# A change to a kernel

A Trainium2 kernel in Tile for eight cores. Each change is traced through the code before it is run; then its result is given, and at the end why.

## The inputs

From the reference program:

~~~python
kernel_name = 'mk_seq_postln_d1_jaxref_r4_db6922'
~~~

The reference program's inputs, by name, type and shape, before any split over the cores:

~~~text
L0_attn_x: bfloat16 [4, 1024, 256]
L0_attn_W_DQ: bfloat16 [256, 64]
L0_attn_W_UQ: bfloat16 [64, 256]
L0_attn_W_QR: bfloat16 [64, 128]
L0_attn_W_DKV: bfloat16 [256, 64]
L0_attn_W_UK: bfloat16 [64, 256]
L0_attn_W_UV: bfloat16 [64, 256]
L0_attn_W_KR: bfloat16 [256, 8]
L0_attn_W_O: bfloat16 [256, 256]
L0_ffn_Wg: bfloat16 [256, 8]
L0_ffn_W1: bfloat16 [8, 256, 512]
L0_ffn_b1: bfloat16 [8, 512]
L0_ffn_W2: bfloat16 [8, 512, 256]
L0_ffn_b2: bfloat16 [8, 256]
~~~

## The kernel

This version passes the check below.

~~~python
import math
import ml_dtypes
import numpy as np
from concourse import bass, mybir
BF = mybir.dt.bfloat16
F32 = mybir.dt.float32
ACTF = mybir.ActivationFunctionType
ALU = mybir.AluOpType
S, D, H, E, F = 1024, 256, 16, 8, 512
NQ = S // 2
EPS = 1e-5
CSC = 1.0 / math.sqrt(24.0)
def input_shard_spec():
    return {"L0_attn_x": (("core_a", "core_b"), None, None)}
def _tables():
    bf = ml_dtypes.bfloat16
    inv = np.repeat(10000.0 ** (-np.arange(0, 8, 2) / 8.0), 2)
    place, krp = np.zeros((128, 4, 128)), np.zeros((128, 128))
    for d in range(8):
        for h in range(H):
            place[h * 8 + d, h // 4, 32 * (h % 4) + 16 + d] = 1.0
        for j in range(4):
            krp[d, 32 * j + 16 + d] = krp[8 + d, 32 * j + 16 + d] = 1.0
    cst = np.concatenate([np.eye(128), place.reshape(128, -1), krp], 1)
    p = np.arange(128)[:, None]
    i = np.arange(64)[None, :]
    tabs = []
    for par in range(2):
        m = np.where(p < 64, i >= p, (i >= p - 64) if par else (i > p - 64)).astype(float)
        cols = [m]
        for c in range(4):
            il = np.arange(64)
            tok = []
            for r in range(2):
                kb = 2 * c + r
                tok += [2 * (64 * kb + il) + par, 2 * (64 * kb + il) + 1 - par]
            ang = np.concatenate(tok)[None] * inv[:, None]
            kt = np.zeros((128, 256))
            kt[0:8], kt[8:16] = np.cos(ang), np.sin(ang)
            aq = (2 * (128 * c + np.arange(128)) + par)[None] * np.tile(inv, 16)[:, None]
            cols += [kt, np.cos(aq), np.sin(aq)]
        tabs.append(np.concatenate(cols, 1))
    return cst.astype(bf), np.stack(tabs).astype(bf)
LAT = {"PE": 200.0, "ACT": 170.0, "DVE": 155.0, "POOL": 160.0, "SP": 1900.0, "IN": 0.0}
class Buf:
    def __init__(self, cls, shape, dtype, name):
        self.cls, self.shape, self.dtype, self.name = (cls,) if isinstance(cls, str) else cls, shape, dtype, name
        self.ops, self.slot, self.tile, self.left = [], None, None, 0
    def __getitem__(self, k):
        return self.tile[k]
class Plan:
    def __init__(self, slots, pools, start):
        self.start, self.slots, self.pools = start, slots, pools
        self.ops, self.lw, self.rd = [], {}, {}
    def buf(self, cls, shape, dtype, name):
        return Buf(cls, shape, dtype, name)
    def op(self, key, alts, r=(), w=(), at=0.0, until=math.inf):
        o = dict(key=key, alts=alts, at=at, until=until, deps=set(), bufs=[], done=None, i=len(self.ops))
        for x in r:
            o["deps"] |= {(p, 1) for p in self.lw.get(x, ())}
        for x in w:
            o["deps"] |= {(p, 1) for p in self.lw.get(x, ())} | {(p, 0) for p in self.rd.get(x, ())}
        for x in w:
            self.lw[x], self.rd[x] = [o["i"]], []
        for x in r:
            self.rd.setdefault(x, []).append(o["i"])
        for x in list(r) + list(w):
            if isinstance(x, Buf) and x not in o["bufs"]:
                o["bufs"].append(x)
                x.left += 1
        self.ops.append(o)
        return o["i"]
    def run(self):
        engs = ("PE", "ACT", "DVE", "POOL", "SP", "IN")
        free = {e: self.start.get(e, 0.0) for e in engs}
        slot_at = {c: [0.0] * n for c, n in self.slots.items()}
        todo = sorted(self.ops, key=lambda o: (o["key"], o["i"]))
        ops, order, t = self.ops, [], 0.0
        def ready(o, eng):
            v = o["at"]
            for p, raw in o["deps"]:
                q = ops[p]
                if q["done"] is None:
                    return None
                v = max(v, q["done"] + (LAT[q["eng"]] if q["eng"] != eng else (130.0 if raw and eng in ("DVE", "ACT", "POOL") else 0.0)))
            for b in o["bufs"]:
                if b.slot is None:
                    v = max(v, min(min(slot_at[c]) for c in b.cls))
            return v
        while todo:
            nxt, placed = math.inf, False
            for o in [o for o in todo if o["until"] <= t]:
                todo.remove(o)
                for b in o["bufs"]:
                    b.left -= 1
                    if b.left == 0 and b.slot is not None:
                        slot_at[b.slot[0]][b.slot[1]] = t
            for o in todo:
                if any(ops[p]["done"] is None for p, _ in o["deps"]):
                    continue
                best = None
                for eng, ns, fn in o["alts"]:
                    v = max(ready(o, eng), free[eng])
                    if v <= t:
                        best = (eng, ns, fn)
                        break
                    nxt = min(nxt, v)
                if best is None:
                    continue
                eng, ns, fn = best
                for b in o["bufs"]:
                    if b.slot is None:
                        b.slot = min(((c, s) for c in b.cls for s in range(len(slot_at[c]))), key=lambda cs: slot_at[cs[0]][cs[1]])
                        slot_at[b.slot[0]][b.slot[1]] = math.inf
                o["eng"], o["start"], o["done"], o["fn"] = eng, t, t + ns, fn
                free[eng] = t + ns
                for b in o["bufs"]:
                    b.left -= 1
                    if b.left == 0:
                        slot_at[b.slot[0]][b.slot[1]] = t + ns + LAT[eng]
                order.append(o)
                todo.remove(o)
                placed = True
                break
            if not placed:
                if nxt is math.inf:
                    raise RuntimeError("no schedule: %s" % todo[0]["key"])
                t = nxt
        self.end = max(o["done"] for o in order)
        for o in order:
            for b in o["bufs"]:
                if b.tile is None:
                    b.tile = self.pools[b.slot[0]].tile(b.shape, b.dtype, tag="%s%d" % b.slot, bufs=1, name=b.name)
            o["fn"]()
def mm(n):
    return max(26.0, n * 0.513 + 2.5)
def act(n):
    return 50 + 0.833 * n
def dv(n, rate=1):
    return (62 + n / rate) / 0.96
def kernel(tc, ins, outs):
    nc = tc.nc
    out = outs[0]
    cst_np, tab_np = _tables()
    cst_d = nc.inline_tensor(cst_np, name="kcst")
    tab_d = nc.inline_tensor(tab_np, name="ktab")
    pid = nc.sync.partition_id()
    par = pid % 2
    x = ins["L0_attn_x"]
    ET = mybir.EngineType
    V_, A_, G_, T_ = nc.vector, nc.scalar, nc.gpsimd, nc.tensor
    with (
        tc.sbuf_pool(name="w", bufs=1) as wp,
        tc.sbuf_pool(name="work", bufs=2) as kp,
        tc.psum_pool(name="ps", bufs=1) as ps_,
        tc.manual_schedule(engines={ET.PE, ET.Activation, ET.DVE, ET.Pool, ET.SP}),
    ):
        def W(shape, name, dt=BF):
            return wp.tile(shape, dt, name=name)
        xo, xh = W([128, 4, D], "xo"), W([128, 4, D], "xh")
        xv = x[0, :, :].rearrange("(t p two) d -> two p t d", two=2, p=128)
        tab = W([128, tab_np.shape[2]], "tab")
        mask = tab[:, 0:64]
        def ld_x(a, b):
            nc.sync.dma_start(out=xo[:, a:b], in_=xv[bass.ds(par, 1), :, a:b, :])
            nc.sync.dma_start(out=xh[:, a:b], in_=xv[bass.ds(1 - par, 1), :, a:b, :])
        ld_x(0, 1)
        nc.sync.dma_start(out=tab[:, 0:576], in_=tab_d[bass.ds(par, 1), :, 0:576])
        cst = W([128, cst_np.shape[1]], "cst")
        ident = cst[:, 0:128]
        placeq = [cst[:, 128 + 128 * g : 256 + 128 * g] for g in range(4)]
        placek = cst[:, 640:768]
        wdq = W([128, 2, 128], "wdq")
        wkv = W([128, 2, 128], "wkv")
        wuv = W([128, 256], "wuv")
        wq = W([128, H, 32], "wq")
        wqr = W([128, 2, 128], "wqr")
        wk = W([128, H, 32], "wk")
        nc.scalar.dma_start(out=cst[:, 0:128], in_=cst_d[:, 0:128])
        zt = W([128, 512], "zt")
        V_.memset(zt[:], 0.0)
        V_.memset(wdq[:, :, 64:128], 0.0)
        V_.memset(wkv[:, :, 0:64], 0.0)
        V_.memset(wqr[64:128], 0.0)
        V_.memset(wq[:], 0.0)
        V_.memset(wk[:], 0.0)
        nc.scalar.dma_start(out=wdq[:, :, 0:64], in_=ins["L0_attn_W_DQ"][:, :].rearrange("(k p) n -> p k n", p=128))
        nc.scalar.dma_start(out=wkv[:, :, 64:128], in_=ins["L0_attn_W_DKV"][:, :].rearrange("(k p) n -> p k n", p=128))
        nc.gpsimd.dma_start(out=wkv[:, :, 0:8], in_=ins["L0_attn_W_KR"][:, :].rearrange("(k p) n -> p k n", p=128))
        nc.gpsimd.dma_start(out=wqr[0:64, 0, :], in_=ins["L0_attn_W_QR"][:, :])
        nc.gpsimd.dma_start(out=wq[0:64, :, 0:16], in_=ins["L0_attn_W_UQ"][:, :].rearrange("c (h d) -> c h d", d=16))
        nc.gpsimd.dma_start(out=wk[64:128, :, 0:16], in_=ins["L0_attn_W_UK"][:, :].rearrange("c (h d) -> c h d", d=16))
        nc.scalar.dma_start(out=cst[:, 128:], in_=cst_d[:, 128:])
        nc.scalar.dma_start(out=wuv[64:128, :], in_=ins["L0_attn_W_UV"][:, :])
        QT = [W([128, 4, 128], "QT%d" % t) for t in range(4)]
        KT = [W([128, 4, 256], "KT%d" % c) for c in range(4)]
        V = [W([128, 2, H, 17], "V%d" % c) for c in range(4)]
        G_.memset(wuv[0:64, :], 0.0)
        fixed = {"PZ": [W([128, 2, 512], "PZ%d" % i) for i in range(6)], "csK": [W([128, 256], "csK%d" % i) for i in range(2)]}
        for i in range(2):
            V_.memset(fixed["csK"][i][0:64], 0.0)
        for c in range(4):
            G_.memset(V[c][:, :, :, 16:17], 1.0)
        for i in range(6):
            G_.memset(fixed["PZ"][i][:, :, 0:64], 0.0)
            if i < 4:
                G_.memset(fixed["PZ"][i][:, :, 256:320], 0.0)
        wo = W([128, 2, D], "wo")
        wg = W([128, 2, E], "wg")
        b1r = W([32, 128], "b1r")
        b2s = W([128, D], "b2s")
        w1 = [W([128, 2, 2, F], "w1_%d" % i) for i in range(4)]
        w2 = [W([128, 2, 4, D], "w2_%d" % i) for i in range(4)]
        ld_x(1, 2)
        nc.sync.dma_start(out=tab[:, 576:], in_=tab_d[bass.ds(par, 1), :, 576:])
        ld_x(2, 4)
        nc.sync.dma_start(out=wo[:], in_=ins["L0_attn_W_O"][:, :].rearrange("(k p) n -> p k n", p=128))
        nc.sync.dma_start(out=wg[:], in_=ins["L0_ffn_Wg"][:, :].rearrange("(k p) n -> p k n", p=128))
        nc.sync.dma_start(out=b1r[:], in_=ins["L0_ffn_b1"][:, :].rearrange("e (t p) -> (e t) p", p=128))
        G_.memset(b2s[:], 0.0)
        nc.sync.dma_start(out=b2s[0:8, :], in_=ins["L0_ffn_b2"][:, :])
        for i in range(4):
            e = 2 * i
            nc.sync.dma_start(out=w1[i][:], in_=ins["L0_ffn_W1"][e : e + 2, :, :].rearrange("e (k p) f -> p e k f", p=128))
            nc.sync.dma_start(out=w2[i][:], in_=ins["L0_ffn_W2"][e : e + 2, :, :].rearrange("e (k p) f -> p e k f", p=128))
        iota8 = W([128, 8], "iota8", F32)
        for e in range(E):
            G_.memset(iota8[:, e : e + 1], float(e))
        nhalf = W([128, 1], "nhalf", F32)
        G_.memset(nhalf[:], -0.5)
        pbp = [W([128, 128], "pbp%d" % t) for t in range(4)]
        for t in range(4):
            G_.memset(pbp[t][:], 0.0)
        slots = {"xsc": 2, "xP": 2, "xPT": 2, "PZ": 6, "csK": 2, "S": 1, "O": 1, "Y": 1, "M": 2}
        for nm, n in (("P", 8), ("xT", 2), ("csQ", 2), ("r1", 2), ("rk", 2), ("rq", 2), ("hs", 6)):
            slots[nm] = n
        for nm, n in (("at", 2), ("aT", 2), ("sml", 8), ("pT", 2)):
            slots[nm] = n
        class Fixed:
            def tile(self, shape, dtype, tag, bufs, name):
                return fixed[tag[:-1]][int(tag[-1])]
        pools = {c: (ps_ if c in ("S", "O", "Y", "M") else Fixed() if c in fixed else kp) for c in slots}
        slots["ix"] = 2
        pools["ix"] = kp
        cur = [Plan(slots, pools, {"POOL": 6500.0, "DVE": 2200.0, "ACT": 3600.0})]
        def op(*a, **k):
            return cur[0].op(*a, **k)
        def buf(*a):
            return cur[0].buf(*a)
        def pe(key, ns, fn, r=(), w=(), at=0.0):
            return op(key, [("PE", ns, fn)], r, w, at)
        def dve(key, ns, fn, r=(), w=(), at=0.0):
            return op(key, [("DVE", ns, fn)], r, w, at)
        def land(name, ns):
            op(-1, [("IN", 0.0, lambda: None)], (), [name], at=ns)
        for nm, ns in (("id", 3600), ("wdq", 4300), ("x0", 4800), ("wkv", 4700), ("wqr", 4600), ("tab0", 5600), ("wq", 5400), ("wk", 6200)):
            land(nm, ns)
        for nm, ns in (("place", 6000), ("wuv", 6000), ("x1", 7200), ("tab1", 8500), ("x2", 9500), ("x3", 9500), ("wo", 10500), ("wg", 10500)):
            land(nm, ns)
        for nm, ns in (("b1r", 11000), ("b2", 11500)):
            land(nm, ns)
        for i in range(4):
            land("w1_%d" % i, 14000 + 3200 * i)
            land("w2_%d" % i, 15600 + 3200 * i)
        wu = buf("Y", [128, 512], F32, "wu")
        for i in range(9):
            pe(-1000, 427, lambda: T_.matmul(wu[:], zt[:, 0:128], zt[:], start=True, stop=True), [], [wu], at=700)
        for i in range(120):
            op(
                1e9,
                [("PE", mm(256), lambda: T_.matmul(wu[:, 0:256], zt[:, 0:128], zt[:, 0:256], start=True, stop=True))],
                [],
                [wu],
                until=17000.0,
            )
        def rot_q():
            V_.tensor_scalar_mul(wqr[0:64, 1, 0::2], wqr[0:64, 0, 1::2], -1.0)
            V_.tensor_copy(wqr[0:64, 1, 1::2], wqr[0:64, 0, 0::2])
        def rot_k():
            V_.tensor_scalar_mul(wkv[:, :, 8:16:2], wkv[:, :, 1:8:2], -1.0)
            V_.tensor_copy(wkv[:, :, 9:16:2], wkv[:, :, 0:8:2])
        def place_k():
            V_.tensor_copy(
                wk[0:16].rearrange("c (g j) d -> c g (j d)", g=4), placek[0:16].unsqueeze(1).to_broadcast([16, 4, 128])
            )
        dve(-1, 160, rot_k, ["wkv"], ["wkv"])
        dve(-1, 160, rot_q, ["wqr"], ["wqr"])
        dve(-1, 200, place_k, ["wk", "place"], ["wk"])
        base = [0, 2, 6, 12, 20]
        def copy_op(key, n, o, i, r, w, first="DVE"):
            alts = [("DVE", dv(n), lambda: V_.tensor_copy(o(), i())), ("ACT", act(n), lambda: A_.copy(o(), i()))]
            op(key, alts if first == "DVE" else alts[::-1], r, w)
        def chunk(c):
            key = 10 * (base[c] - 7) if c else -100
            tb = tab[:, 64 + 512 * c : 64 + 512 * c + 512]
            tk = "tab0" if c == 0 else "tab1"
            xT = [buf("xT", [128, 2, 2, 64], BF, "xT%d" % k) for k in range(2)]
            for k in range(2):
                tp = buf("M", [128, 2, 128], BF, "tp")
                def tr(k=k, tp=tp):
                    for hf, src in ((0, xo), (1, xh)):
                        T_.transpose(tp[:, hf, :], src[:, c, k * 128 : (k + 1) * 128], ident)
                pe(key, 2 * mm(128), tr, ["x%d" % c, "id"], [tp])
                copy_op(
                    key,
                    256,
                    lambda k=k: xT[k][:].rearrange("p r h i -> p h r i"),
                    lambda tp=tp: tp[:].rearrange("p h (r i) -> p h r i", i=64),
                    [tp],
                    [xT[k]],
                )
            def xf(k):
                return xT[k][:].rearrange("p r h i -> p (r h i)")
            cp = buf("M", [128, 256], F32, "cp")
            def f_c():
                for k in range(2):
                    T_.matmul(cp[:], wkv[:, k, :], xf(k), start=k == 0, stop=k == 1)
            pe(key, 2 * mm(256), f_c, [xT[0], xT[1], "wkv"], [cp])
            qc = buf("M", [128, 128], F32, "qc")
            def f_qc():
                for k in range(2):
                    T_.matmul(qc[:].rearrange("p (r i) -> p r i", i=64), wdq[:, k, :], xT[k][:, :, 0, :], start=k == 0, stop=k == 1)
            pe(key, 2 * mm(128), f_qc, [xT[0], xT[1], "wdq"], [qc])
            csK = buf("csK", [128, 256], BF, "csK")
            dve(key, dv(256), lambda: V_.tensor_mul(csK[0:16], cp[0:16], tb[0:16, 0:256]), [cp, tk], [csK])
            copy_op(key, 256, lambda: csK[64:128], lambda: cp[64:128], [cp], ["csk%d" % c, csK], "ACT")
            csQ = buf("csQ", [128, 128], BF, "csQ")
            copy_op(key, 128, lambda: csQ[:], lambda: qc[:], [qc], [csQ])
            qp = buf("M", [128, 2, 128], F32, "qp")
            def f_qr():
                for i in range(2):
                    T_.matmul(qp[:, i], wqr[:, i, :], csQ[:], start=True, stop=True)
            pe(key, 2 * mm(128), f_qr, [csQ, "wqr"], [qp])
            r1 = buf("r1", [128, 2, 128], BF, "r1")
            rq = buf("rq", [128, 128], BF, "rq")
            dve(key, dv(256), lambda: V_.tensor_mul(r1[:], qp[:], tb[:, 256:512].rearrange("p (a b) -> p a b", a=2)), [qp, tk], [r1])
            dve(key, dv(128, 2), lambda: V_.tensor_add(rq[:], r1[:, 0], r1[:, 1]), [r1], [rq])
            for gp in range(2):
                kq = key + gp
                qg = buf("M", [128, 2, 128], F32, "qg")
                def f_q(gp=gp, qg=qg):
                    for i in range(2):
                        g = 2 * gp + i
                        T_.matmul(qg[:, i], wq[:, 4 * g : 4 * g + 4, :].rearrange("c h d -> c (h d)"), csQ[:], start=True, stop=False)
                        T_.matmul(qg[:, i], placeq[g], rq[:], start=False, stop=True)
                pe(kq, 4 * mm(128), f_q, [csQ, rq, "wq", "place"], [qg])
                copy_op(kq, 256, lambda gp=gp: QT[c][:, 2 * gp : 2 * gp + 2, :], lambda qg=qg: qg[:], [qg], ["QT%d.%d" % (c, gp)], "ACT")
                kp_ = buf("M", [128, 2, 256], F32, "kps")
                def f_k(gp=gp, kp_=kp_):
                    for i in range(2):
                        g = 2 * gp + i
                        T_.matmul(kp_[:, i], wk[:, 4 * g : 4 * g + 4, :].rearrange("c h d -> c (h d)"), csK[:], start=True, stop=True)
                pe(kq, 2 * mm(256), f_k, [csK, "wk"], [kp_])
                copy_op(kq, 512, lambda gp=gp: KT[c][:, 2 * gp : 2 * gp + 2, :], lambda kp_=kp_: kp_[:], [kp_], ["KT%d.%d" % (c, gp)])
            vps = buf("M", [128, 2, 256], F32, "vps")
            def f_v():
                for r in range(2):
                    T_.matmul(vps[:, r], csK[:, 128 * r : 128 * r + 128], wuv[:], start=True, stop=True)
            pe(key + 2, 2 * mm(256), f_v, [csK, "wuv"], [vps])
            copy_op(
                key + 2,
                512,
                lambda: V[c][:, :, :, 0:16],
                lambda: vps[:].rearrange("p r (h d) -> p r h d", d=16),
                [vps],
                ["V%d" % c],
            )
        b1t = W([128, 32], "b1t", F32)
        b1p = buf("M", [128, 32], BF, "b1p")
        pe(60, 130, lambda: T_.transpose(b1p[:], b1r[:], cst[0:32, 0:32]), ["b1r", "id"], [b1p])
        dve(60, dv(32), lambda: V_.tensor_copy(b1t[:], b1p[:]), [b1p], ["b1t"])
        ost = {}
        def attention(t):
            n_all = 16 * (2 * t + 2)
            cnt = [0]
            o = buf("O", [128, H, 17], F32, "o_ps")
            ost[t] = o
            full = list(range(2 * t))
            parts = [[(g, True, full[:2])] for g in range(4)]
            if t == 0:
                parts = [parts[0] + parts[1], parts[2] + parts[3]]
            if t == 2:
                parts += [[(g, False, full[2:]), (g + 1, False, full[2:])] for g in (0, 2)]
            if t == 3:
                parts += [[(g, False, full[2:])] for g in range(4)]
            for si, step in enumerate(parts):
                key = 10 * (base[t] + si)
                first = step[0][1]
                segs, off = [], 0
                for g, _, kbs in step:
                    if first:
                        segs += [(g, 2 * t + 1, off, off + 64, 64), (g, 2 * t, off + 128, off + 128, 0)]
                        off += 256
                    segs += [(g, kb, off + 128 * i, off + 128 * i, 0) for i, kb in enumerate(kbs)]
                    off += 128 * len(kbs)
                lo, hi, two = 64 if first else 0, off, t == 0
                ncol = off - 64 * len(step) if first else off
                s = buf("S", [128, 4, 512], F32, "s_ps")
                def cols(ap, lo=lo, hi=hi, two=two):
                    return ap.rearrange("p j (g c) -> p j g c", g=2)[:, :, :, 64:256] if two else ap[:, :, lo:hi]
                def qk(s=s, segs=segs):
                    for g, kb, p0, c0, q0 in segs:
                        kc = 128 * (kb % 2)
                        for j in range(4):
                            r = slice(32 * j, 32 * j + 32)
                            T_.matmul(
                                s[:, j, c0 : c0 + 128 - q0], KT[kb // 2][r, g, kc : kc + 128], QT[t][r, g, q0:128], start=True, stop=True
                            )
                cks = sorted({sg[1] // 2 for sg in segs})
                gps = sorted({sg[0] // 2 for sg in segs})
                pe(
                    key,
                    220 + ncol * 0.513,
                    qk,
                    ["KT%d.%d" % (ck, gp) for ck in cks for gp in gps] + ["QT%d.%d" % (t, gp) for gp in gps],
                    [s],
                )
                for hf in range(2):
                    P = buf("PZ" if first else "P", [128, 2, 512], BF, "P")
                    op(
                        key,
                        [
                            (
                                "ACT",
                                act(2 * ncol),
                                lambda s=s, P=P, hf=hf, cols=cols: A_.activation(
                                    cols(P[:]), cols(s[:, 2 * hf : 2 * hf + 2]), ACTF.Exp, scale=CSC
                                ),
                            )
                        ],
                        [s],
                        [P],
                    )
                    for mi in range(len(step) if first else 0):
                        def mk(eng, P=P, mi=mi):
                            seg = P[:, :, 256 * mi + 64 : 256 * mi + 192].rearrange("p j (a b) -> p j a b", b=64)
                            eng.tensor_mul(seg, seg, mask.unsqueeze(1).unsqueeze(1).to_broadcast([128, 2, 2, 64]))
                        al = [("DVE", dv(256, 2), lambda f=mk: f(V_))]
                        if t:
                            al = [("POOL", 640, lambda f=mk: f(G_))] + al
                        op(key, al, [P, "tab0"], [P])
                    def pv(P=P, segs=segs, hf=hf):
                        for g, kb, p0, c0, q0 in segs:
                            for i in range(2):
                                h = 4 * g + 2 * hf + i
                                T_.matmul(
                                    o[:, h, :],
                                    P[:, i, p0 : p0 + 128],
                                    V[kb // 2][:, kb % 2, h, :],
                                    start=cnt[0] == 0,
                                    stop=cnt[0] == n_all - 1,
                                    skip_group_check=True,
                                )
                                cnt[0] += 1
                    pe(key, 27.0 * 2 * len(segs), pv, [P] + ["V%d" % ck for ck in cks], [o])
        def ln(key, dst, src, r, w, g):
            sm = buf("sml", [128, 16], F32, "lnsm")
            dve(key, dv(256), lambda: V_.bn_stats(sm[:, 0:6], src()), r, [sm])
            dve(key, 75, lambda: V_.bn_aggr(sm[:, 6:8], sm[:, 0:6]), [sm], [sm])
            dve(key, 70, lambda: V_.tensor_scalar_add(sm[:, 8:9], sm[:, 7:8], EPS), [sm], [sm])
            op(key, [("POOL", 460, lambda: G_.tensor_tensor(sm[:, 9:10], sm[:, 8:9], nhalf[:], ALU.pow))], [sm], [sm])
            dve(key, dv(256), lambda: V_.tensor_scalar(dst(), src(), sm[:, 6:7], sm[:, 9:10], ALU.subtract, ALU.mult), [sm] + r, w)
        x1 = [W([128, D], "x1_%d" % t) for t in range(4)]
        x1T = [W([128, 2, 128], "x1T%d" % i) for i in range(4)]
        pb = [W([128, 8], "pb%d" % t, F32) for t in range(4)]
        acc = [W([128, D], "acc%d" % t, F32) for t in range(4)]
        xT_of = {t: (t, 0) for t in range(4)}
        okb = W([128, 4, H], "okb")
        ones = W([128, 128], "ones")
        G_.memset(ones[:], 1.0)
        lim = W([128, 4], "lim", F32)
        G_.iota(lim[:], pattern=[[256, 4]], base=2, channel_multiplier=2, allow_small_or_imprecise_dtypes=True)
        dve(50, 100, lambda: V_.reciprocal(lim[:], lim[:]), [], ["lim"])
        dve(50, 200, lambda: V_.tensor_scalar_mul(lim[:], lim[:], 5000.0), ["lim"], ["lim"])
        def post(t, routed=True, check=True):
            key = 10 * base[t + 1] - 5
            o = ost[t]
            sm = buf("sml", [128, 72], F32, "sm")
            rd = sm
            at = buf("at", [128, H, 16], BF, "at")
            dve(key, 165, lambda: V_.reciprocal(sm[:, 0:16].unsqueeze(2), o[:, :, 16:17]), [o], [sm])
            dve(
                key,
                dv(256),
                lambda: V_.tensor_mul(at[:], o[:, :, 0:16], sm[:, 0:16].unsqueeze(2).to_broadcast([128, H, 16])),
                [o, sm],
                [at],
            )
            if check:
                dve(key + 1, 80, lambda: V_.tensor_scalar(sm[:, 16:32], sm[:, 0:16], 1e-7, None, ALU.is_ge), [sm], [sm])
                dve(
                    key + 1,
                    80,
                    lambda: V_.scalar_tensor_tensor(okb[:, t, :], sm[:, 0:16], lim[:, t : t + 1], sm[:, 16:32], ALU.is_le, ALU.mult),
                    [sm, "lim"],
                    ["ok%d" % t],
                )
            ap = buf("M", [128, 2, 128], BF, "aT_ps")
            def f_t():
                atf = at[:].rearrange("p h d -> p (h d)")
                for k in range(2):
                    T_.transpose(ap[:, k, :], atf[:, 128 * k : 128 * k + 128], ident)
            pe(key, 2 * mm(128), f_t, [at], [ap])
            aT = buf("aT", [128, 2, 128], BF, "aT")
            copy_op(key, 256, lambda: aT[:], lambda: ap[:], [ap], [aT])
            wps = buf("M", [128, 256], F32, "w_ps")
            def f_wo():
                T_.matmul(wps[:], ident, xo[:, t, :], start=True, stop=False)
                for k in range(2):
                    T_.matmul(wps[:], aT[:, k, :], wo[:, k, :], start=False, stop=k == 1)
            pe(key, 3 * mm(256), f_wo, [aT, "wo"], [wps])
            ln(key, lambda: x1[t][:], lambda: wps[:], [wps], ["x1_%d" % t], None)
            xt = buf("M", [128, 2, 128], BF, "xt_ps")
            def f_xt():
                for k in range(2):
                    T_.transpose(xt[:, k, :], x1[t][:, 128 * k : 128 * k + 128], ident)
            pe(key, 2 * mm(128), f_xt, ["x1_%d" % t], [xt])
            ui, uo = xT_of[t]
            copy_op(key, 256, lambda: x1T[ui][:, :, uo : uo + 128], lambda: xt[:], [xt], ["x1T%d" % t])
            if routed:
                route(t)
        def route(t):
            key = 10 * base[t + 1] - 5
            ui, uo = xT_of[t]
            lps = buf("M", [128, 8], F32, "l_ps")
            def f_l():
                for k in range(2):
                    T_.matmul(lps[:], x1T[ui][:, k, uo : uo + 128], wg[:, k, :], start=k == 0, stop=k == 1)
            key += 2
            pe(key, 60, f_l, ["x1T%d" % t, "wg"], [lps])
            sr = buf("sml", [128, 64], F32, "sr")
            lg, mx, ixf, ex, m1 = (sr_ for sr_ in (slice(0, 8), slice(8, 16), slice(24, 32), slice(32, 40), slice(40, 48)))
            ixb = buf("ix", [128, 8], mybir.dt.uint32, "ixb")
            def f1():
                V_.tensor_copy(sr[:, lg], lps[:])
            def f2():
                V_.max(sr[:, mx], sr[:, lg])
            def f3():
                V_.tensor_scalar_mul(sr[:, 48:49], sr[:, 8:9], -1.0)
            def f4():
                A_.activation(sr[:, ex], sr[:, lg], ACTF.Exp, bias=sr[:, 48:49], accum_out=sr[:, 49:50])
            def f5():
                V_.max_index(ixb[:], sr[:, mx], sr[:, lg])
            def f6():
                V_.tensor_copy(sr[:, ixf], ixb[:])
            def f7():
                V_.tensor_scalar(sr[:, m1], iota8[:], sr[:, 24:25], None, ALU.is_equal)
            def f8():
                V_.scalar_tensor_tensor(sr[:, m1], iota8[:], sr[:, 25:26], sr[:, m1], ALU.is_equal, ALU.add)
            def f9():
                V_.reciprocal(sr[:, 50:51], sr[:, 49:50])
            def f10():
                V_.scalar_tensor_tensor(pb[t][:], sr[:, ex], sr[:, 50:51], sr[:, m1], ALU.mult, ALU.mult)
            def f11():
                V_.tensor_copy(pbp[t][:, 0:8], pb[t][:])
            dve(key, 80, f1, [lps], [sr])
            dve(key, 80, f2, [sr], [sr])
            dve(key, 80, f3, [sr], ["nm%d" % t, sr])
            dve(key, 80, f5, [sr], [ixb])
            op(key, [("ACT", 100, f4)], [sr], [sr])
            dve(key, 80, f6, [ixb], [sr])
            dve(key, 130, f7, [sr], [sr])
            dve(key, 130, f8, [sr], [sr])
            dve(key, 80, f9, [sr], [sr])
            dve(key, 130, f10, [sr], ["pb%d" % t])
            dve(key, 80, f11, ["pb%d" % t], ["pbp%d" % t])
            key += 1
            pt = buf("M", [128, 128], BF, "pt_ps")
            pT = buf("pT", [128, 128], BF, "pT")
            pe(key, mm(128), lambda: T_.transpose(pt[:], pbp[t][:], ident), ["pbp%d" % t], [pt])
            copy_op(key, 128, lambda: pT[:], lambda: pt[:], [pt], [pT])
            bps = buf("M", [128, 256], F32, "b_ps")
            pe(key, mm(256), lambda: T_.matmul(bps[:], pT[:], b2s[:], start=True, stop=True), [pT, "b2"], [bps])
            dve(key, dv(256), lambda: V_.tensor_add(acc[t][:], bps[:], x1[t][:]), [bps, "x1_%d" % t], ["acc%d" % t])
        def moe(ui, tiles, key, wait=True):
            nt, n = len(tiles), 128 * len(tiles)
            hb = {}
            def first(e):
                for f0 in (0, 2):
                    h = buf(("M", "S") if ui == 3 else "M", [128, 2, n], F32, "h_ps")
                    hs = buf("hs", [128, 2, n], BF, "hs")
                    hb[e, f0] = hs
                    def f_w1(h=h, f0=f0):
                        for i in range(2):
                            for k in range(2):
                                T_.matmul(
                                    h[:, i],
                                    w1[e // 2][:, e % 2, k, 128 * (f0 + i) : 128 * (f0 + i) + 128],
                                    x1T[ui][:, k, :],
                                    start=k == 0,
                                    stop=k == 1,
                                )
                    def ev(is_act, h=h, hs=hs, f0=f0):
                        for i in range(2):
                            b = b1t[:, 4 * e + f0 + i : 4 * e + f0 + i + 1]
                            if is_act:
                                A_.activation(hs[:, i], h[:, i], ACTF.Relu, bias=b)
                            else:
                                V_.tensor_scalar(hs[:, i], h[:, i], b, 0.0, ALU.add, ALU.max)
                    k_ = key + 10 * e
                    pe(k_, 4 * mm(n), f_w1, ["x1T%d" % ui, "w1_%d" % (e // 2)] + (["acc%d" % ui] if wait and e == 0 else []), [h])
                    op(
                        k_,
                        [("ACT", 2 * act(n), lambda f=ev: f(True)), ("DVE", 2 * dv(n), lambda f=ev: f(False))],
                        [h, "b1t"],
                        [hs],
                    )
            def second(e):
                k_ = key + 10 * e + 1
                for i, t in enumerate(tiles):
                    y = buf(("Y", "S") if ui > 1 else "Y", [128, 256], F32, "y_ps")
                    def f_w2(y=y, i=i):
                        for f in range(4):
                            T_.matmul(y[:], hb[e, f // 2 * 2][:, f % 2, 128 * i : 128 * i + 128], w2[e // 2][:, e % 2, f, :], start=f == 0, stop=f == 3)
                    def f_a(y=y, t=t):
                        V_.scalar_tensor_tensor(acc[t][:], y[:], pb[t][:, e : e + 1], acc[t][:], ALU.mult, ALU.add)
                    pe(k_, 4 * mm(256), f_w2, [hb[e, 0], hb[e, 2], "w2_%d" % (e // 2)], [y])
                    dve(k_ - 5, dv(256) + 60, f_a, [y, "pb%d" % t, "acc%d" % t], ["acc%d" % t])
            first(0)
            for e in range(E):
                if e + 1 < E:
                    first(e + 1)
                second(e)
            un, slot = ((0, 0), (0, 1), (1, 0), (2, 0))[ui]
            obs = obt[un]
            for i, t in enumerate(tiles):
                ln(key + 90, lambda i=i: obs[:, slot, :], lambda t=t: acc[t][:], ["acc%d" % t], ["ob%d.%d" % (un, slot)], None)
        unit = ([0, 1], [2], [3])
        obt = [W([128, len(u), 256], "ob%d" % i) for i, u in enumerate(unit)]
        evt = [W([128, 8, len(u) * 256], "ev%d" % i) for i, u in enumerate(unit)]
        evt2 = [W([128, 8, len(u) * 256], "ex%d" % i) for i, u in enumerate(unit)]
        def send(ui, evt=evt):
            tiles, ev_t, obs = unit[ui], evt[ui], obt[ui]
            nt = len(tiles)
            def f():
                with tc.collective(replica_groups=[list(range(8))], shared_outs=[ev_t[:]], sems=1) as cc:
                    (rv,) = cc.sems
                    inc = cc.remote_dma_broadcast_einops(
                        ev_t[:], obs[:].rearrange("p a b -> p (a b)"), remote_sem=rv, repeat="R p f -> S p R f"
                    )
                    cc.wait_inc(rv, inc, acquire=[ev_t[:]])
                for i, t in enumerate(tiles):
                    o = out[:, :, :].rearrange("b (t p two) d -> t p b two d", t=4, p=128, two=2)[t]
                    src = ev_t[:, :, 256 * i : 256 * i + 256].rearrange("p (b two) d -> p b two d", two=2)
                    if nt == 2:
                        for two in range(2):
                            nc.sync.dma_start(out=o[:, :, two], in_=src[:, :, two])
                    elif ui == 2:
                        nc.sync.dma_start(out=o[:, 0:2], in_=src[:, 0:2])
                        nc.scalar.dma_start(out=o[:, 2:4], in_=src[:, 2:4])
                    else:
                        nc.sync.dma_start(out=o, in_=src)
            op(1500 + ui, [("POOL", 1500, f)], ["ob%d.%d" % (ui, i) for i in range(nt)], ["sent%d" % ui])
        mskn, mska = W([128, 2, 128], "mskn"), W([128, 2, 128], "mska", F32)
        def exact_masks():
            m2 = buf("P", [128, 2, 64], BF, "m2")
            mp = buf("M", [128, 128], BF, "mp")
            def f1():
                for i in range(2):
                    V_.tensor_copy(m2[:, i, :], mask)
            def f2():
                V_.memset(mskn[:, 0, :], 1.0)
                V_.memset(mskn[:, 1, :], 0.0)
                V_.tensor_copy(mskn[0:64, 0, :], mp[0:64])
                V_.tensor_copy(mskn[64:128, 1, :], mp[64:128])
                V_.tensor_scalar(mska[:], mskn[:], -1.0, 30000.0, ALU.add, ALU.mult)
            dve(0, 400, f1, [], [m2])
            pe(0, 100, lambda: T_.transpose(mp[:], m2[:].rearrange("p a b -> p (a b)"), ident), [m2], [mp])
            dve(0, 800, f2, [mp], ["mskn"])
        def attention_exact(t):
            nk = 256 * (t + 1)
            o = buf("O", [128, H, 17], F32, "o_ps")
            ost[t] = o
            for h in range(H):
                g, r = h // 4, slice(32 * (h % 4), 32 * (h % 4) + 32)
                s = buf("S", [128, 1024], F32, "s_ps")
                def f_s(s=s, g=g, r=r):
                    for c in range(t + 1):
                        T_.matmul(s[:, 256 * c : 256 * c + 256], QT[t][r, g, :], KT[c][r, g, :], start=True, stop=True)
                pe(0, 600, f_s, [], [s])
                sc = buf("xsc", [128, 1024], F32, "xsc")
                P = buf("xP", [128, 1024], BF, "xP")
                sm = buf("sml", [128, 4], F32, "xm")
                def f_v(s=s, sc=sc, sm=sm):
                    V_.tensor_scalar(sc[:, 0:nk], s[:, 0:nk], 80.0, -80.0, ALU.min, ALU.max)
                    last = sc[:, nk - 256 : nk].rearrange("p (r k) -> p r k", r=2)
                    V_.tensor_mul(last, last, mskn[:])
                    V_.tensor_add(last, last, mska[:])
                    V_.reduce_max(sm[:, 0:1], sc[:, 0:nk], mybir.AxisListType.X)
                    V_.tensor_scalar_mul(sm[:, 1:2], sm[:, 0:1], -CSC)
                dve(0, 3000, f_v, [s, "mskn"], [sc, sm])
                op(
                    0,
                    [("ACT", 900, lambda P=P, sc=sc, sm=sm: A_.activation(P[:, 0:nk], sc[:, 0:nk], ACTF.Exp, scale=CSC, bias=sm[:, 1:2]))],
                    [sc, sm],
                    [P],
                )
                tp = buf("Y", [128, 8, 128], BF, "xtp")
                PT = buf("xPT", [128, 8, 128], BF, "xPT")
                def f_t(P=P, tp=tp):
                    for kb in range(2 * t + 2):
                        T_.transpose(tp[:, kb, :], P[:, 128 * kb : 128 * kb + 128], ident)
                def f_o(PT=PT, h=h):
                    for kb in range(2 * t + 2):
                        T_.matmul(
                            o[:, h, :],
                            PT[:, kb, :],
                            V[kb // 2][:, kb % 2, h, :],
                            start=h == 0 and kb == 0,
                            stop=h == H - 1 and kb == 2 * t + 1,
                            skip_group_check=True,
                        )
                pe(0, 500, f_t, [P], [tp])
                dve(0, 600, lambda PT=PT, tp=tp: V_.tensor_copy(PT[:, 0 : 2 * t + 2], tp[:, 0 : 2 * t + 2]), [tp], [PT])
                pe(0, 250, f_o, [PT], [o])
        for c in range(4):
            chunk(c)
        for t in range(4):
            attention(t)
            post(t)
        for t in range(4):
            moe(t, [t], 1000 + 100 * t, wait=t < 3)
        for ui in range(3):
            send(ui)
        flag = W([128, 4], "flag", mybir.dt.int32)
        fmine, fall = W([128, 2], "fmine"), W([128, 8, 2], "fall")
        fsm = W([128, 2], "fsm", F32)
        def f_flag():
            V_.tensor_reduce(fsm[:], okb[:].rearrange("p (a t) h -> p a (t h)", a=2), mybir.AxisListType.X, ALU.add)
            V_.tensor_copy(fmine[:], fsm[:])
        def f_send():
            with tc.collective(replica_groups=[list(range(8))], shared_outs=[fall[:]], sems=1) as cc:
                (rv,) = cc.sems
                inc = cc.remote_dma_broadcast_einops(fall[:], fmine[:], remote_sem=rv, repeat="R p f -> S p R f")
                cc.wait_inc(rv, inc, acquire=[fall[:]])
        dve(1290, 250, f_flag, ["ok%d" % t for t in range(4)], ["fmine"])
        op(1290, [("POOL", 1500, f_send)], ["fmine"], ["fsent"])
        op(1290, [("IN", 4500, lambda: None)], ["fsent"], ["fall"])
        fps = buf(("M", "S"), [128, 16], F32, "fps")
        pe(1372, 60, lambda: T_.matmul(fps[:], ones[:], fall[:].rearrange("p r f -> p (r f)"), start=True, stop=True), ["fall"], [fps])
        fs2 = buf("sml", [128, 4], F32, "fs2")
        dve(1372, 130, lambda: V_.reduce_sum(fs2[:, 0:1], fps[:], mybir.AxisListType.X), [fps], [fs2])
        dve(1372, 80, lambda: V_.tensor_scalar(flag[:, 0:1], fs2[:, 0:1], -1.0, 65536.0, ALU.mult, ALU.add), [fs2], ["flag"])
        regs = {}
        def f_load():
            regs["bad"] = nc.values_load(
                flag[0:1, 0:1], min_val=0, max_val=65536, skip_runtime_bounds_check_because="65536 minus a count of at most 65536 ones"
            )
        op(1372, [("IN", 100, f_load)], ["flag"], ["bad"], at=0)
        cur[0].run()
        print('PLAN', cur[0].end, [(k, sum(o['done'] - o['start'] for o in cur[0].ops if o.get('eng') == k)) for k in ('PE', 'ACT', 'DVE', 'POOL')])
        with tc.If(regs["bad"] > 0):
            def part(f, *a, **k):
                cur[0] = Plan(slots, pools, {})
                f(*a, **k)
                cur[0].run()
            part(exact_masks)
            for t in range(4):
                part(attention_exact, t)
                part(post, t, check=False)
                part(moe, t, [t], 1000)
            for ui in range(3):
                part(send, ui, evt2)
~~~

## The check

Each version is built for the chip and then run in the instruction-level simulator with its race detector on. The run must end, and the outputs must be finite and agree with the reference within bounds. A version can fail by a data race, a semaphore race, a deadlock, NaN or inf, wrong values, a read of memory that it has not written, or a refusal by the build. The simulator fills memory that was never written with NaN and refuses most reads of bytes that still belong to an earlier tile. Tile gives a tile its slot at its first write; tiles of one tag take their slots in the order in which the code first writes them, while other ready work may be reordered; a deadlock over slots is found when the kernel is built.

## Change 1, to the kernel above

~~~diff
--- before.py
+++ after.py
@@ -231,7 +231,7 @@
         pbp = [W([128, 128], "pbp%d" % t) for t in range(4)]
         for t in range(4):
             G_.memset(pbp[t][:], 0.0)
-        slots = {"xsc": 2, "xP": 2, "xPT": 2, "PZ": 6, "csK": 2, "S": 1, "O": 1, "Y": 1, "M": 2}
+        slots = {"xsc": 2, "xP": 2, "xPT": 2, "PZ": 6, "csK": 2, "S": 2, "O": 1, "Y": 1, "M": 2}
         for nm, n in (("P", 8), ("xT", 2), ("csQ", 2), ("r1", 2), ("rk", 2), ("rq", 2), ("hs", 6)):
             slots[nm] = n
         for nm, n in (("at", 2), ("aT", 2), ("sml", 8), ("pT", 2)):
@@ -370,6 +370,7 @@
         pe(60, 130, lambda: T_.transpose(b1p[:], b1r[:], cst[0:32, 0:32]), ["b1r", "id"], [b1p])
         dve(60, dv(32), lambda: V_.tensor_copy(b1t[:], b1p[:]), [b1p], ["b1t"])
         ost = {}
+        halves = (0, 1)
         def attention(t):
             n_all = 16 * (2 * t + 2)
             cnt = [0]
@@ -395,27 +396,30 @@
                     off += 128 * len(kbs)
                 lo, hi, two = 64 if first else 0, off, t == 0
                 ncol = off - 64 * len(step) if first else off
-                s = buf("S", [128, 4, 512], F32, "s_ps")
                 def cols(ap, lo=lo, hi=hi, two=two):
                     return ap.rearrange("p j (g c) -> p j g c", g=2)[:, :, :, 64:256] if two else ap[:, :, lo:hi]
-                def qk(s=s, segs=segs):
+                cks = sorted({sg[1] // 2 for sg in segs})
+                gps = sorted({sg[0] // 2 for sg in segs})
+                need = ["KT%d.%d" % (ck, gp) for ck in cks for gp in gps] + ["QT%d.%d" % (t, gp) for gp in gps]
+                ss = [buf("S", [128, 2, 512], F32, "s_ps") for _ in range(2)]
+                def qk(js, ss=ss, segs=segs):
                     for g, kb, p0, c0, q0 in segs:
                         kc = 128 * (kb % 2)
-                        for j in range(4):
+                        for j in js:
                             r = slice(32 * j, 32 * j + 32)
                             T_.matmul(
-                                s[:, j, c0 : c0 + 128 - q0], KT[kb // 2][r, g, kc : kc + 128], QT[t][r, g, q0:128], start=True, stop=True
+                                ss[j // 2][:, j % 2, c0 : c0 + 128 - q0],
+                                KT[kb // 2][r, g, kc : kc + 128],
+                                QT[t][r, g, q0:128],
+                                start=True,
+                                stop=True,
                             )
-                cks = sorted({sg[1] // 2 for sg in segs})
-                gps = sorted({sg[0] // 2 for sg in segs})
-                pe(
-                    key,
-                    220 + ncol * 0.513,
-                    qk,
-                    ["KT%d.%d" % (ck, gp) for ck in cks for gp in gps] + ["QT%d.%d" % (t, gp) for gp in gps],
-                    [s],
-                )
+                if t not in halves:
+                    pe(key, 220 + ncol * 0.513, lambda f=qk: f(range(4)), need, ss)
                 for hf in range(2):
+                    s = ss[hf]
+                    if t in halves:
+                        pe(key + hf, 220 + ncol * 0.513, lambda f=qk, hf=hf: f((2 * hf, 2 * hf + 1)), need, [s])
                     P = buf("PZ" if first else "P", [128, 2, 512], BF, "P")
                     op(
                         key,
@@ -424,7 +428,7 @@
                                 "ACT",
                                 act(2 * ncol),
                                 lambda s=s, P=P, hf=hf, cols=cols: A_.activation(
-                                    cols(P[:]), cols(s[:, 2 * hf : 2 * hf + 2]), ACTF.Exp, scale=CSC
+                                    cols(P[:]), cols(s[:]), ACTF.Exp, scale=CSC
                                 ),
                             )
                         ],
@@ -461,10 +465,10 @@
             op(key, [("POOL", 460, lambda: G_.tensor_tensor(sm[:, 9:10], sm[:, 8:9], nhalf[:], ALU.pow))], [sm], [sm])
             dve(key, dv(256), lambda: V_.tensor_scalar(dst(), src(), sm[:, 6:7], sm[:, 9:10], ALU.subtract, ALU.mult), [sm] + r, w)
         x1 = [W([128, D], "x1_%d" % t) for t in range(4)]
-        x1T = [W([128, 2, 128], "x1T%d" % i) for i in range(4)]
+        x1T = [W([128, 2, n], "x1T%d" % i) for i, n in enumerate((256, 128, 128))]
         pb = [W([128, 8], "pb%d" % t, F32) for t in range(4)]
         acc = [W([128, D], "acc%d" % t, F32) for t in range(4)]
-        xT_of = {t: (t, 0) for t in range(4)}
+        xT_of = {0: (0, 0), 1: (0, 128), 2: (1, 0), 3: (2, 0)}
         okb = W([128, 4, H], "okb")
         ones = W([128, 128], "ones")
         G_.memset(ones[:], 1.0)
@@ -577,7 +581,7 @@
             hb = {}
             def first(e):
                 for f0 in (0, 2):
-                    h = buf(("M", "S") if ui == 3 else "M", [128, 2, n], F32, "h_ps")
+                    h = buf(("M", "S") if ui == 2 else "M", [128, 2, n], F32, "h_ps")
                     hs = buf("hs", [128, 2, n], BF, "hs")
                     hb[e, f0] = hs
                     def f_w1(h=h, f0=f0):
@@ -598,7 +602,7 @@
                             else:
                                 V_.tensor_scalar(hs[:, i], h[:, i], b, 0.0, ALU.add, ALU.max)
                     k_ = key + 10 * e
-                    pe(k_, 4 * mm(n), f_w1, ["x1T%d" % ui, "w1_%d" % (e // 2)] + (["acc%d" % ui] if wait and e == 0 else []), [h])
+                    pe(k_, 4 * mm(n), f_w1, ["x1T%d" % t for t in tiles] + ["w1_%d" % (e // 2)] + (["acc%d" % t for t in tiles] if wait else []), [h])
                     op(
                         k_,
                         [("ACT", 2 * act(n), lambda f=ev: f(True)), ("DVE", 2 * dv(n), lambda f=ev: f(False))],
@@ -608,7 +612,7 @@
             def second(e):
                 k_ = key + 10 * e + 1
                 for i, t in enumerate(tiles):
-                    y = buf(("Y", "S") if ui > 1 else "Y", [128, 256], F32, "y_ps")
+                    y = buf(("Y", "S") if ui else "Y", [128, 256], F32, "y_ps")
                     def f_w2(y=y, i=i):
                         for f in range(4):
                             T_.matmul(y[:], hb[e, f // 2 * 2][:, f % 2, 128 * i : 128 * i + 128], w2[e // 2][:, e % 2, f, :], start=f == 0, stop=f == 3)
@@ -621,10 +625,9 @@
                 if e + 1 < E:
                     first(e + 1)
                 second(e)
-            un, slot = ((0, 0), (0, 1), (1, 0), (2, 0))[ui]
-            obs = obt[un]
+            obs = obt[ui]
             for i, t in enumerate(tiles):
-                ln(key + 90, lambda i=i: obs[:, slot, :], lambda t=t: acc[t][:], ["acc%d" % t], ["ob%d.%d" % (un, slot)], None)
+                ln(key + 90, lambda i=i: obs[:, i, :], lambda t=t: acc[t][:], ["acc%d" % t], ["ob%d.%d" % (ui, i)], None)
         unit = ([0, 1], [2], [3])
         obt = [W([128, len(u), 256], "ob%d" % i) for i, u in enumerate(unit)]
         evt = [W([128, 8, len(u) * 256], "ev%d" % i) for i, u in enumerate(unit)]
@@ -718,8 +721,9 @@
         for t in range(4):
             attention(t)
             post(t)
-        for t in range(4):
-            moe(t, [t], 1000 + 100 * t, wait=t < 3)
+        moe(0, [0, 1], 1000)
+        moe(1, [2], 1200)
+        moe(2, [3], 1400, wait=False)
         for ui in range(3):
             send(ui)
         flag = W([128, 4], "flag", mybir.dt.int32)
@@ -758,6 +762,7 @@
             for t in range(4):
                 part(attention_exact, t)
                 part(post, t, check=False)
-                part(moe, t, [t], 1000)
+            for ui in range(3):
+                part(moe, ui, unit[ui], 1000)
             for ui in range(3):
                 part(send, ui, evt2)
~~~

### Trace

1. The hunks, in order.
 - `slots`: "S" goes from 1 to 2.
 - `attention`: the one `s` of [128,4,512] F32 becomes two `ss` of [128,2,512] F32. For t in `halves` = (0, 1) there is one PE op per half, at `key + hf`. For t = 2, 3 one PE op writes both.
 - The exponential reads `s[:]` of its half.
 - `x1T`: three tiles, 256, 128 and 128 wide. `xT_of` puts tiles 0 and 1 in the first.
 - `moe`: three units, the first with n = 256. "S" is allowed for `h` at ui == 2 and for `y` at ui ≥ 1. The read lists cover all tiles of the unit, and `wait` holds for every e.
 - `obs = obt[ui]`, slot i. The calls and the fallback follow the units.

2. PSUM space. Before: S 8 KiB (4 banks), O 16·17·4 = 1088 B (1 bank), Y 1, M 2, total 8. After: S is 2 × 4 KiB = 4 banks, total 8 again. `attention_exact` asks "S" for 1024·4 = 4 KiB, which fits a slot. At n = 256 `h` is 2·256·4 = 2 KiB, one bank. `hs` grows by 512 B × 6 = 3 KiB; a rough sum of the SBUF tiles is near 150 KiB, so this is small.

3. Are the score matmuls still legal? `ss[j // 2][:, j % 2, c0:...]` gives each row group j its own 2 KiB bank, as the Trainium skill asks in its PSUM page for different row tiles. The largest `off` is 512, so no output crosses a bank. For t = 0 `cols(s[:])` splits 512 into two groups of 256 and reads 64:256; the segments write 64:128 and 128:256 of each group. Written and read columns agree.

4. Could late binding mix steps? `qk` holds `ss` and `segs` as defaults, the lambdas hold `f=qk` and `hf=hf`, and the exponential holds `s=s`. The tile t is closed over per call. That closes it.

5. `x1T` for unit 0: `post(0)` writes columns 0:128 and `post(1)` writes 128:256. `f_w1` reads all 256 and lists "x1T0" and "x1T1". `f_w2` takes `128 * i` of `hs`. `ln` writes `obt[0][:, i, :]` under "ob0.i", the names that `send` lists. In the fallback all `post` parts are emitted before any `moe` part. No byte is read unwritten.

6. `h[:, 0]` and `h[:, 1]` share a bank. Their groups run one after the other, and the second `start=True` clears bits, not data, so the finished sum stays. Closed.

7. Does `Plan.run` handle an op that needs two fresh buffers of one class? For each unslotted buffer `ready` takes `min(min(slot_at[c]) for c in b.cls)`. Both buffers of the t = 2 and t = 3 op see the same minimum, so one free S slot makes the op ready. At placement the first buffer takes the minimum and sets it to `math.inf`. The second takes the minimum of what remains.

8. Numbers for that. Let S0 be free at 0 and S1 be held with no end known: `slot_at["S"]` = [finite, inf]. `ss[0]` takes S0 and the list is [inf, inf]. `min` over equal values returns the first, so `ss[1]` takes S0 too. Both become tiles of tag "S0" with `bufs=1`. `qk` then writes `ss[0]` (j = 0, 1), `ss[1]` (j = 2, 3), and for the next segment `ss[0]` again. The write to `ss[1]` needs the release of `ss[0]`, whose later writes stand behind it in the PE order and whose reader is an exponential emitted afterwards. That is a cycle over a slot.

9. With [inf, finite] instead, `ss[0]` takes S1 and `ss[1]` takes S0, still held by an earlier tile. That only waits for an earlier tile's readers, which do not need the new `qk`. So the dangerous case is S0 freed while S1's last reader is not yet placed. A release becomes finite as soon as the last reader is placed: `slot_at = t + ns + LAT[eng]`.

10. Can it occur inside t = 2, 3? Both exponentials become ready together; the second is placed when the first ends at T, and S0 is free at T + 170. An ACT op of more than 170 ns between them could do it. `f4` costs 100. A 256-column copy costs 263, but post's copies try DVE first, so it needs DVE busy at that instant. This is possible but rare.

11. Could `y` or `h` of `moe` hold an S slot then? `moe(1)` needs acc2 and its PE ops have keys from 1200, while every waiting score op has a key of at most 190 and takes a free S slot first. That suspicion closes.

12. The step from t = 1 to t = 2. In t = 1, `ncol` = 448: a half costs 220 + 230 = 450 on PE and 50 + 0.833·896 = 796 on ACT. Let exp1 of key 40 end at E. S1 is free at E + 170; the half at key 51 runs at best to E + 620, and its exponential starts at E + 820. exp0 of key 50 ends at E + 796, so S0 is free at E + 966. The t = 2 op with key 60 is then safe by 146 ns.

13. What can delay the key 51 half by more than 146? PV of key 40 (216 ns) has a lower key, chunk 3 has keys 50 to 52, post(0) has key 15, and a started filler of 131 ns is not interrupted. With a delay of 200 the half ends at E + 820 and its exponential starts at E + 1020. At E + 966 PE may take the key 60 op with S1 still inf, which is step 8. Another lower-key PE op in that gap would cover it. PE is heavily loaded in that phase, so both are plausible; the full plan cannot be run by hand.

14. Weighing. Shapes, banks, names and dependences of the regrouping hold. The one real fault is the two-buffer slot choice: it puts `ss[0]` and `ss[1]` into one slot whenever the op is placed with S0 free and S1's reader not yet placed. The margin at key 60 is 146 ns against ops of 131 to 450 ns, with further chances in the t = 2 and t = 3 steps. A slot deadlock at build time is somewhat more likely than a pass; wrong values or races are unlikely.

Verdict before the run: it deadlocks (chance of passing: 42 in 100).

### Result

The version deadlocked.

~~~text
concourse.bass_interp.DeadlockException: Deadlock detected!
Tile s_ps_881 (needed by I-884, InstMatmult from kernel.py::410) is waiting for a slot of tag 'S0' of pool 'ps' (bufs=1); all of that tag's slots are held by s_ps_880.
If the tiles on a line above must be live at the same time, raise bufs= for their tag or give some of them another tag.
Core 0, ins I-885, InstMatmult from kernel.py::410 deadlocked waiting for instruction I-884, InstMatmult from kernel.py::410 to start in instruction I-885
Core 0, ins I-886, InstMatmult from kernel.py::410 deadlocked waiting for instruction I-885, InstMatmult from kernel.py::410 to start in instruction I-886
Core 0, ins I-890, InstMatmult from kernel.py::410 deadlocked waiting for instruction I-886, InstMatmult from kernels/tile_own_9
~~~

## Trying a fix

Steps 7 and 8 found this fault. The message has `s_ps_881`, needed by I-884, waiting for tag 'S0' (`bufs=1`) held by `s_ps_880`. A repair is to make `ready` count one free slot for each fresh buffer.

~~~diff
--- before.py
+++ after.py
@@ -86,5 +86,6 @@
             for b in o["bufs"]:
                 if b.slot is None:
-                    v = max(v, min(min(slot_at[c]) for c in b.cls))
+                    k = sum(a.slot is None and a.cls == b.cls for a in o["bufs"][: o["bufs"].index(b)])
+                    v = max(v, sorted(x for c in b.cls for x in slot_at[c])[k])
             return v
         while todo:
~~~

The second buffer of a t = 2 or t = 3 score op now tests the second smallest time, so both S slots are free when the op is placed and the two picks differ. The index stays in range, since S has 2 slots. No memory is added. The remaining risk is another fault in the regrouped plan, or a different order of ops that exposes one. Single-buffer ops are tested as before, so a pass is likely. Chance of passing: 84 in 100.

The patched version passed the check.

The pass bears out that `ready` counted too few slots; it does not show at which step of the plan the two tiles met. The patch cures the fault for the check and keeps the whole regrouping; the patched version was not run on a chip. A t = 2 or 3 score op is now placed only with both S slots free, which its two tiles need. The count compares whole `cls` tuples, so different tuples that share a class would still be missed; no printed op has such a pair.

## Why change 1 failed

The rule comes from the code of `Plan.run`: buffers that one op takes together need distinct slots, so readiness has to count them, while the pick in the placement trusts that test. Before the change each score op took one `s` from a single S slot, and no op took two fresh buffers of one class. The minimum over the class was then a sufficient test.

On a chip. The build stops while the instructions are being ordered, so no program exists and nothing reaches a chip.

The trace in hindsight. Steps 7 and 8 decided it. Recounted: 448 columns, 450 and 796 ns, PV 216 and the 146 ns margin agree.

False in step 13: "a started filler of 131 ns"; `mm(256)` is 131.3 + 2.5 = 133.8. Step 14 repeats it in "131 to 450 ns". It stays below 146 either way. Step 2's "near 150 KiB" is low: with every slot used, the shapes of the SBUF tiles add up to about 169 KiB. Nothing turned on it.

Step 10 names only post's copies and leaves out chunk 3's ACT-first copies, keys 50 and 51, which can also come between two exponentials. "PE is heavily loaded" in step 13 was a guess. The failure and the pass of the patched version bear out that S0 became free with S1 unknown; whether at key 60, as step 12 weighs, neither run shows. The trace named no second fault, and the patched version showed none.

To carry over. When a hand-written planner's op first takes two fresh buffers of one slot class, check that its readiness test demands two free slots, and run the placement with one slot at infinity.
